# A change to a kernel

A Trainium2 kernel in raw Bass. Each change is traced through the code before it is run; then its result is given, and at the end why.

## The inputs

The reference program's inputs, by name, type and shape:

~~~text
x: float32 [6250, 128]
src: int32 [100000]
dst: int32 [100000]
edge_attr_4: float32 [100000, 4]
edge_attr_64: float32 [100000, 64]
edge_attr_8: float32 [100000, 8]
edge_weight: float32 [100000]
node_vec1: float32 [6250, 1]
L0_gnn_W: float32 [128, 128]
L0_gnn_gamma: float32 [128]
L0_gnn_beta: float32 [128]
L1_gnn_W_msg: float32 [128, 128]
L1_gnn_b_msg: float32 [128]
L1_gnn_W_upd: float32 [128, 128]
L1_gnn_b_upd: float32 [128]
L2_gnn_w1: float32 [320, 128]
L2_gnn_b1: float32 [128]
L2_gnn_w2: float32 [128, 128]
L2_gnn_b2: float32 [128]
L2_gnn_wg: float32 [320, 128]
L2_gnn_bg: float32 [128]
L2_gnn_wu: float32 [256, 128]
L2_gnn_bu: float32 [128]
L3_gnn_w_lin1_s: float32 [32, 32]
L3_gnn_w_lin1_v: float32 [32, 32]
L3_gnn_fc_w1: float32 [8, 64]
L3_gnn_fc_w2: float32 [64, 128]
L3_gnn_w_lin2_s: float32 [64, 32]
L3_gnn_w_lin2_v: float32 [64, 32]
~~~

## The kernel

This version passes the check below. Parts that the changes do not touch are left out, as marked.

~~~python
from contextlib import ExitStack
import concourse.bass as bass
from concourse import mybir
ALU = mybir.AluOpType
ACT = mybir.ActivationFunctionType
F32 = mybir.dt.float32
I32 = mybir.dt.int32
BF16 = mybir.dt.bfloat16
AX = mybir.AxisListType
P = 128
N = 6250
E = 100000
D = 128
NB = (N + P - 1) // P
NBT = NB + 1
ROWS = (E + P - 1) // P
EPAD = ROWS * P
RING = 16
GROUP = RING // 2
CHUNKS = (ROWS + NB - 1 + P - 1) // P
ITEMS = (ROWS + NB - 1 + RING - 1) // RING * RING
# ... lines 22 to 35 left out
QUADS = ITEMS // 4
ROWS4 = (ROWS + 3) // 4
LAST4 = ROWS - 4 * (ROWS4 - 1)
# ... lines 39 to 43 left out
def gnn_layers(nc, x, src, dst, edge_attr_4, edge_attr_64, edge_attr_8, edge_weight,
               W0, gamma, beta, Wmsg, bmsg, Wupd, bupd, w1, b1, w2, b2, wg, bg, wu, bu,
               wl1s, wl1v, fc1, fc2, wl2s, wl2v, out):
    with ExitStack() as ctx:
        ctx.enter_context(nc.allow_non_contiguous_dma(reason="single columns and interleaved weights, once each"))
        def sb(name, shape, dt=F32):
            return ctx.enter_context(nc.sbuf_tensor(name, shape, dt))
        def sem(name):
            return ctx.enter_context(nc.semaphore(name))
        def dram(name, shape, dt=F32):
            return nc.dram_tensor(name, shape, dt, kind="Internal").ap()
# ... lines 55 to 61 stand in the diff
                 dram("table2", [NBT * P, 256]), dram("table3", [NBT * P, 128])]
        x_and_big = sb("x_and_big", [P, NBT * D + BIGW])
        X = x_and_big[:, 0:NBT * D].rearrange("p (b f) -> p b f", f=D)
        big = x_and_big[:, NBT * D:NBT * D + BIGW]
        Tz = big[:, 0:NBT * 128].rearrange("p (b f) -> p b f", f=128)
        acc = [big[:, 0:NBT * 128].rearrange("p (b f) -> p b f", f=128),
               big[:, 0:NBT * 129].rearrange("p (b f) -> p b f", f=129),
               big[:, 0:NBT * 128].rearrange("p (b f) -> p b f", f=128),
# ... lines 70 to 78 left out
        ident, ones, iota = sb("ident", [P, P]), sb("ones", [P, P]), sb("iota", [P, P])
# ... lines 80 to 86 left out
        WPQ, We2, w2s, wus = sb("WPQ", [P, 512]), sb("We2", [P, 256]), sb("w2s", [P, P]), sb("wus", [P, 2, P])
# ... lines 88 to 93 left out
        def view(at, shape):
            n = 1
            for d in shape:
                n *= d
            assert at + n <= WORK
            v = work[:, at:at + n]
            if len(shape) == 2:
                return v.rearrange("p (a b) -> p a b", b=shape[1])
            if len(shape) == 3:
                return v.rearrange("p (a b c) -> p a b c", b=shape[1], c=shape[2])
            return v
        pre_s, sg = view(0, [4, 256]), view(1024, [8, 256])
        sil, silT = view(3072, [4, 128]), view(3584, [4, 128])
        msg, ohT = view(4096, [4, L3W]), view(5376, [4, 128])
        a12 = view(6400, [RING, 12])
        w_it, to_spare = view(5888, [META]), view(1024 + 2048, [META])
        gam, bet, bn = view(6784, [D]), view(6912, [D]), view(0, [4, D])
        pre2, sg2 = view(0, [4, 256]), view(1024, [2, 4, 128])
# ... lines 112 to 118 stand in the diff
        fc2q = fc_both[:, 256:512]
        pr3 = view(1152, [2048]).rearrange("p (s j c t f) -> p s j c t f", s=2, j=4, c=2, t=4)
        tmp3 = view(4608, [256]).rearrange("p (j t f) -> p j t f", j=4, t=2)
        sum3 = view(4864, [128]).rearrange("p (j f) -> p j f", j=4)
        src_row = view(6144, [META]).bitcast(I32)
        G1 = big[:, NBT * 129:NBT * 129 + RING1 * 129].rearrange("p (r f) -> p r f", f=129)
        m_row = big[:, 8 * META:9 * META].bitcast(I32)
        aT3, hid3 = view(0, [2, 128]), view(256, [2, 256])
        a8q, a4q = view(768, [8, 4, 8]), view(1024, [8, 4, 4])
        xn, hT, aT = view(0, [2, 4, P]), view(1024, [2, 512]), view(2048, [2, 1024])
        an, su = view(4096, [2, 4, P]), view(5120, [2, 512])
# ... lines 130 to 157 left out
        bank = [psum[:, i * 512:(i + 1) * 512] for i in range(8)]
        w3 = psum[:, 2 * 512 + 256:3 * 512 + 256].rearrange("p (j c f) -> p j c f", j=4, f=MUL)
        phase_end = sem("phase_end")
        inputs_in, weights_in, const_ready, kept = sem("inputs_in"), sem("weights_in"), sem("const_ready"), sem("kept")
        dve_step = sem("dve_step")
        counts_ready, starts_ready, plan_ready = sem("counts_ready"), sem("starts_ready"), sem("plan_ready")
        blk_count, sign_count, blocks_ready, blocks_out = sem("blk_count"), sem("sign_count"), sem("blocks_ready"), sem("blocks_out")
        small_copied, a64_copied, tails_in, tail_ready = sem("small_copied"), sem("a64_copied"), sem("tails_in"), sem("tail_ready")
        sort_in, sort_out = [sem(f"sort_in{k}") for k in range(2)], [sem(f"sort_out{k}") for k in range(2)]
        sort_base, sort_bin = sem("sort_base"), sem("sort_bin")
        sort_rank, sort_pos, sort_go = sem("sort_rank"), sem("sort_pos"), sem("sort_go")
        meta_rows, meta_rel, meta_T, meta_out = sem("meta_rows"), sem("meta_rel"), sem("meta_T"), sem("meta_out")
        gate = sem("gate")
        attr_in = [sem(f"attr_in{k}") for k in range(RING)]
# ... lines 172 to 180 stand in the diff
        def Phase(name, names):
            return {n: sem(f"{name}_{n}") for n in names.split()}
        scattered = [sem(f"scattered{k}") for k in range(COPIES)]
        sums_in, SUMS_BEFORE = attr_in[8:13], 16 * (ITEMS // RING)
        EDGE = [Phase("l0", "idx_ready oh_ready t_done ev_done row_done w_done same_ready dup_done spare_done sum_done out_ready"),
                Phase("l1", "oh_ready agg_done acc_done t_done ev_done e_done e_ready"),
                Phase("l2", "oh_ready t_done ev_done eg_done pre_done add_done sil_done gate_done "
                            "t2_done ev2_done m_done msg_done agg_done acc_done"),
                Phase("l3", "oh_ready t_done ev_done h_done hid_done w_done "
                            "prod_done vec_done es_done agg_done acc_done")]
        pre = Phase("pre", "ln_ready rstd_ready scaled_ready xn_ready x_added t_done tT_ready mm_done evac q_hi q_rest q_mid q_done")
# ... lines 192 to 200 left out
        def held(eng, s, value):
            eng.wait_ge(s, value)
            eng.sem_inc(gate, 1)
# ... lines 204 to 219 left out
        def quad_steps(eng, depth, top, body, turn):
            for k in range(8):
                if k % 4 == 0:
                    top(4 * k)
                body(k, k, lambda lag: k >= lag)
            with eng.Fori(8, QUADS, turn) as q:
                for k in range(turn):
                    if k % 4 == 0:
                        top(q * 4 + 4 * k)
                    body(q + k, k, lambda lag: True)
            for k in range(depth):
                if k % 4 == 0:
                    top(ITEMS + 4 * k)
                body(QUADS + k, k, lambda lag: k < lag)
        def row_steps(eng, turn, depth, top, body):
            for q in range(16):
# ... lines 236 to 242 stand in the diff
                        top(q * 4 + 4 * k)
                    body(q + k, k, lambda lag: True, lambda lag: True)
            for q in range(whole, depth):
                if q % 4 == 0:
                    top(4 * q)
                body(q, q % 16, lambda lag: q - lag < ROWS4, lambda lag: q - lag < QUADS)
        def upto(value, most):
            return min(value, most) if isinstance(value, int) else value
        def landed(each, ring, q, k, lag):
            if isinstance(q, int):
                return each * ((q - lag) // ring + 1)
            return (q - k) * (each // ring) + each * ((k - lag) // ring + 1)
# ... lines 255 to 272 left out
        row = lambda v: v.rearrange("(a n) -> a n", a=1)
# ... lines 274 to 292 left out
        def _(sp):
# ... lines 294 to 320 left out
            def load_attributes(layer):
                ph = EDGE[layer]
                freed = ph["dup_done"]
                regs = [sp.alloc_register(f"row{layer}_{k}") for k in range(RING)]
                def top(turn):
                    sp.load(regs, row_row[0:1, bass.ds(turn + LEAD, RING)])
                def load(k, turn):
                    r = sp.snap(regs[k], min_val=0, max_val=ROWS - 1)
                    sp.dma_start(src_b[:, k, :], e_src[bass.ds(r * P, P), :].rearrange("e o -> (o e)").partition_broadcast(P)
                                 ).then_inc(attr_in[k], 16)
                half = sp.value_load(copy_to[0:1, 0:1], min_val=0, max_val=EPAD)
                def copy(at, n):
                    for to, of in ((e_a64, edge_attr_64), (e_a8, edge_attr_8), (e_a4, edge_attr_4)):
                        even = lambda a: a.rearrange("e k -> (e k)").rearrange("(q c) -> q c", q=16 if n == FIRST else P)
                        sp.dma_start(even(to[bass.ds(half + at, n), :]),
                                     even(of[bass.ds(at, n) if not isinstance(at, int) else slice(at, at + n), :])).then_inc(a64_copied, 16)
                top(0)
                for k in range(RING):
                    load(k, 0)
                copy(0, FIRST)
                with sp.Fori(RING, ITEMS - RING + 1, RING) as turn:
                    copy((turn - RING) * (PIECE // RING) + FIRST, PIECE)
                    top(turn)
                    for k in range(RING):
                        held(sp, freed, turn + (k - RING + 1))
# ... lines 346 to 376 stand in the diff
                    if row(8):
                        held(sp, ph["vec_done"], 3 * q - 21)
                        held(sp, ph["es_done"], 2 * q - 14)
                    n = LAST4 if isinstance(q, int) and q == ROWS4 - 1 else 4
                    at_rows = slice(q * 4 * P, q * 4 * P + n * P) if isinstance(q, int) else bass.ds(q * (4 * P), 4 * P)
                    for to, of in ((a8q, e_a8), (a4q, e_a4)):
                        sp.dma_start(to[:, k % 8, 0:n, :], of[at_rows, :].rearrange("(j p) f -> p j f", p=P)).then_inc(attr3[k % 8], 16)
                row_steps(sp, 16, ROWS4, lambda item: None, body)
# ... lines 385 to 390 left out
            for layer in range(4):
# ... lines 392 to 415 left out
                if layer == 3:
                    sp.dma_start(X[:, KEEP:NBT, :], x_keep).then_inc(kept, 16)
                    stores_out = 0
                    for i, b, n in batches(3):
                        sp.wait_ge(POST[3]["final"], i + 1)
                        whole = min(b + n, NB - 1) - b
                        if whole > 0:
                            sp.dma_start(out[b * P:(b + whole) * P, :].rearrange("(b p) d -> p b d", p=P),
                                         X[:, b:b + whole, :]).then_inc(out_done, 16)
# ... lines 425 to 442 left out
        def _(pool):
# ... lines 444 to 455 left out
            g.memset(ident[:], 0.0).then_inc(const_ready, 1)
# ... lines 457 to 535 left out
            whole = ROWS // P
            pool.wait_ge(tail_ready, 3)
            pool.dma_start(m_r[:, 0:whole * P].rearrange("p (c e) -> p c e", e=P),
                           rows128(e_src)[0:whole * P, :].rearrange("(c p) e -> p c e", p=P)).then_inc(meta_rows, 16)
            pool.dma_start(m_r[0:ROWS - whole * P, whole * P:META], rows128(e_src)[whole * P:ROWS, :]).then_inc(meta_rows, 16)
# ... lines 541 to 556 left out
            for k in range(COPIES):
                pool.wait_ge(scattered[k], 16 * (ITEMS // COPIES + 1))
# ... lines 559 to 564 left out
            for layer in range(1, 4):
# ... lines 566 to 575 left out
                for n in range(ITEMS if layer == 2 else ROWS):
# ... lines 577 to 580 left out
                    pool.indirect_dma_start(to, None, tab,
                                            bass.IndirectOffsetOnAxis(ap=of[:, n:n + 1], axis=0)).then_inc(quad_in[n // 4 % 4], 16)
# ... lines 583 to 585 left out
        def _(pe):
# ... lines 587 to 591 left out
            for k in range(3):
                mm = t.transpose(bank[7][:, k * P:(k + 1) * P], wraw[:, k, :], ident[:])
            mm.then_inc(meta_T, 1)
            m_f = big[:, 3 * META:7 * META]
            pe.wait_ge(meta_rel, 1)
            for q in range(4 * CHUNKS):
# ... lines 598 to 600 left out
                t.transpose(bank[1 + b][:, 0:P], m_f[:, q * P:(q + 1) * P], ident[:]).then_inc(meta_T, 1)
            for c in range(CHUNKS):
# ... lines 603 to 605 left out
                mm = t.transpose(bank[2][0:1, (c % 4) * P:(c % 4 + 1) * P] if c < 4 else bank[3][0:1, (c % 4) * P:(c % 4 + 1) * P],
                                 it_a[:, c:c + 1], ident[:])
            mm.then_inc(meta_T, 1)
            barrier(pe)
            def node_tables(layer):
                u, count = batches_before(layer), len(batches(layer))
                Wt = [W0T, WmT, WPQ, Wl1][layer][:]
                for i, b, n in batches(layer) + [(count, 0, 0)]:
                    if i < count:
# ... lines 615 to 617 left out
                        for j in range(n):
                            mm = t.transpose(bank[i % 2][:, j * P:(j + 1) * P], xn[:, i % 2, j, :], ident[:])
                        mm.then_inc(pre["t_done"], 1)
                    if i >= 1:
# ... lines 622 to 627 left out
                        for at_bank, c, wid, bias in parts:
# ... lines 629 to 632 left out
                                t.matmul(to[:, 0:m * wid], ones_b[0:3, :], repeat(bias, m), start=True, stop=False)
                            for j in range(m):
                                mm = t.matmul(to[:, j * wid:(j + 1) * wid], hT[:, o, j * P:(j + 1) * P], Wt[:, c:c + wid],
                                              start=bias is None, stop=bias is None or j == m - 1)
                        mm.then_inc(pre["mm_done"], 1)
                barrier(pe)
            def edges1():
                ph, wid = EDGE[1], acc[1].shape[2]
# ... lines 641 to 670 stand in the diff
                            slot = pe.snap(regs[k % 4 * 4 + j], min_val=0, max_val=ROWS - 1) % RING1
# ... lines 672 to 677 stand in the diff
                ph = EDGE[0]
                regs = [pe.alloc_register(f"zblk{k}") for k in range(RING)]
                def top(turn):
                    pe.load(regs, blk_row[0:1, bass.ds(turn + (LEAD - 4), RING)])
                def body(n, k, turn, live):
                    if live(1):
                        s = (k - 1) % RING
                        if live(1 + 2):
                            pe.wait_ge(ph["ev_done"], n - 1 - 1)
                        pe.wait_ge(ph["oh_ready"], n - 1 + 1)
                        t.transpose(bank[s % 2][:, 0:P], oh[:, s, :], ident[:]).then_inc(ph["t_done"], 1)
                    if live(4):
                        s = (k - 4) % RING
                        if live(4 + 2):
                            pe.wait_ge(ph["w_done"], n - 4 - 1)
                        pe.wait_ge(ph["ev_done"], n - 4 + 1)
                        b = pe.snap(regs[k], min_val=0, max_val=NB)
                        t.matmul(bank[2 + s % 2][:, 0:P], ohT[:, s % 4, :], at(Tz, b), start=True, stop=True).then_inc(ph["row_done"], 1)
                    if live(5):
                        s = (k - 5) % RING
                        if live(5 + 2):
                            pe.wait_ge(ph["out_ready"], n - 5 - 1)
                        pe.wait_ge(ph["same_ready"], n - 5 + 1)
                        pe.wait_ge(ph["w_done"], n - 5 + 1)
                        t.matmul(bank[4 + s % 2][:, 0:P], same[:, s % 4, :], scaled[:, s % 4, :], start=True, stop=True).then_inc(ph["sum_done"], 1)
                edge_steps(pe, 5, top, body)
                barrier(pe)
            def edges2():
                ph = EDGE[2]
                regs = [pe.alloc_register(f"qblk{k}") for k in range(RING)]
                def top(item):
                    pe.load(regs, blk_row[0:1, bass.ds(item + (LEAD - 4), RING)])
                def body(q, k, live):
                    if live(1):
                        pe.wait_ge(ph["ev_done"], q)
                        if live(2):
                            pe.wait_ge(ph["add_done"], q - 1)
                        for j in range(4):
                            b = pe.snap(regs[k % 4 * 4 + j], min_val=0, max_val=NB)
                            for piece in range(3):
                                mm = t.matmul(bank[1 + j // 2][:, j % 2 * 256:j % 2 * 256 + 256], ohT2[:, j, :],
                                              Qp[:, bass.ds(b, 1), piece * 256:(piece + 1) * 256].rearrange("p o f -> p (o f)"),
                                              start=(piece == 0), stop=(piece == 2))
                        mm.then_inc(ph["pre_done"], 1)
                    if live(2):
# ... lines 723 to 725 left out
                        for j in range(4):
                            mm = t.transpose(bank[3][:, j * P:(j + 1) * P], sil2[:, j, :], ident[:])
                        mm.then_inc(ph["t2_done"], 1)
                    if live(0):
                        pe.wait_ge(ph["oh_ready"], q + 1)
                        if live(1):
                            pe.wait_ge(ph["ev_done"], q)
                        for j in range(4):
                            mm = t.transpose(bank[0][:, j * P:(j + 1) * P], oh[:, k % 4 * 4 + j, :], ident[:])
                        mm.then_inc(ph["t_done"], 1)
                    if live(2):
# ... lines 737 to 740 left out
                        for j in range(4):
                            mm = t.matmul(bank[5][:, j * P:(j + 1) * P], silT2[:, j, :], w2s[:], start=False, stop=(j == 3))
                        mm.then_inc(ph["m_done"], 1)
                    if live(3):
# ... lines 745 to 747 left out
                        for j in range(4):
                            mm = t.matmul(bank[6 + (k - 3) % 2][:, j * P:(j + 1) * P], oh[:, (k - 3) % 4 * 4 + j, :],
                                          msg2[:, (k - 3) % 2, j, :], start=True, stop=True)
                        mm.then_inc(ph["agg_done"], 1)
                quad_steps(pe, 3, top, body, 4)
                barrier(pe)
            def edges3():
                ph = EDGE[3]
                pe.wait_ge(fc_ready, 1)
                regs = [pe.alloc_register(f"mrow_{k}") for k in range(RING)]
                def top(item):
                    pe.load(regs, row_row[0:1, bass.ds(item + (LEAD - 16), RING)])
                def body(q, k, row, item):
                    if row(1):
                        if row(2):
                            pe.wait_ge(ph["hid_done"], q - 1)
                        pe.wait_ge(ph["ev_done"], q)
                        for h in range(2):
                            mm = t.matmul(bank[1][:, h * P:(h + 1) * P], fc1q[:, h, :], aT3[0:32, (k - 1) % 2, :], start=True, stop=True)
                        mm.then_inc(ph["h_done"], 1)
# ... lines 768 to 774 stand in the diff
                        pe.wait_ge(ph["vec_done"], upto(3 * q - 9, 3 * ROWS4))
                        pe.wait_ge(ph["es_done"], upto(2 * q - 6, 2 * ROWS4))
                        if item(6):
                            pe.wait_ge(ph["acc_done"], 4 * q - 20)
                        for j in range(4):
                            slot = pe.snap(regs[k % 4 * 4 + j], min_val=0, max_val=ROWS - 1) % RING3
                            mm = t.matmul(bank[4 + k % 2 * 2 + j // 2][:, j % 2 * 256:j % 2 * 256 + 256], oh[:, k % 4 * 4 + j, :],
                                          at(msg3, slot), start=True, stop=True)
                        mm.then_inc(ph["agg_done"], 1)
                    if row(2):
                        if row(3):
                            pe.wait_ge(ph["prod_done"], q - 2)
                        pe.wait_ge(ph["hid_done"], q - 1)
                        for j in (0, 2, 1, 3):
                            h = j // 2 * 64
                            mm = t.matmul(w3[:, j, :, :].rearrange("p c f -> p (c f)"),
                                          hid3[h:h + 64, k % 2, j % 2 * P:j % 2 * P + P], fc2q[h:h + 64, 2 * h:2 * h + P], start=True, stop=True)
                        mm.then_inc(ph["w_done"], 1)
                row_steps(pe, 16, QUADS + 4, top, body)
                barrier(pe)
            def node_updates(layer):
                ph, count = POST[layer], len(batches(1))
                bias = {1: bias3[:, BR_UPD:BR_UPD + P], 2: bias3[:, BR_BU:BR_BU + P], 3: None}[layer]
                for i, b, n in batches(1) + [(count, 0, 0)]:
                    if i < count:
# ... lines 800 to 804 left out
                        for j in range(n):
                            of = {1: [acc[1][:, b + j, 0:P]], 2: [xn[:, i % 2, j, :], an[:, i % 2, j, :]],
                                  3: [acc[3][:, b + j, 0:P], acc[3][:, b + j, P:2 * P]]}[layer]
                            for q, from_ in enumerate(of):
                                mm = t.transpose(bank[i % 2 + 2 * q][:, j * P:(j + 1) * P], from_, ident[:])
                        mm.then_inc(ph["t_done"], 1)
                    if i >= 1:
# ... lines 812 to 819 left out
                        for j in range(m):
                            for q, w in enumerate(weights):
                                of = (hT if layer == 2 and q == 0 else aT)[:, o, (q if layer == 3 else 0) * 512 + j * P:(q if layer == 3 else 0) * 512 + (j + 1) * P]
                                mm = t.matmul(to[:, j * P:(j + 1) * P], of, w, start=(bias is None and q == 0),
                                              stop=(q == len(weights) - 1 and (bias is None or j == m - 1)))
                        mm.then_inc(ph["mm_done"], 1)
                barrier(pe)
            def batch_sums():
                ph = POST[0]
                for which, (ready, done) in enumerate((("total_done", "mean_sum"), ("squared", "var_sum"))):
                    for c in range(5):
# ... lines 831 to 835 left out
                        for lo, n, rows in parts:
                            mm = t.matmul(bank[which][:, 0:n], ones[0:rows, :], big[0:rows, at0 + lo:at0 + lo + n],
                                          start=(c == 0 and lo == 0), stop=(c == 4 and lo == 1024))
                    mm.then_inc(ph[done], 1)
# ... lines 840 to 848 left out
        def _(act):
# ... lines 850 to 862 left out
            def node_tables(layer):
# ... lines 864 to 867 left out
                for i, b, n in batches(layer) + [(count, 0, 0), (count + 1, 0, 0)]:
                    if i < count:
                        act.wait_ge(pre["t_done"], u + i + 1)
# ... lines 871 to 873 left out
                    if 2 <= i:
                        o, (_, b, m) = i % 2, batches(layer)[i - 2]
                        act.wait_ge(pre["mm_done"], u + i - 1)
                        if layer == 2:
                            a.activation(Qp[:, b:b + m, 0:256], bank[4 + o][:, 0:m * 256].rearrange("p (b f) -> p b f", f=256),
                                         ACT.Copy).then_inc(pre["q_hi"], 1)
                        if layer and stores(layer, o, i - 2):
                            act.wait_ge(stored[o], 16 * stores(layer, o, i - 2))
                        to = out_s[:, o, 0:m * wid] if layer else flat3(Tz[:, b:b + m, :])
                        a.activation(to, bank[2 + o][:, 0:m * wid], func).then_inc(pre["evac"], 1)
# ... lines 884 to 904 stand in the diff
                def body(n, k, turn, live):
                    if live(2):
                        s = (k - 2) % RING
                        act.wait_ge(ph["t_done"], n - 2 + 1)
                        if live(2 + 4):
                            act.wait_ge(ph["row_done"], n - 2 - 3)
                        a.activation(ohT[:, s % 4, :], bank[s % 2][:, 0:P], ACT.Copy).then_inc(ph["ev_done"], 1)
                    if live(4):
                        s = (k - 4) % RING
                        act.wait_ge(ph["row_done"], n - 4 + 1)
                        if live(4 + 4):
                            act.wait_ge(ph["sum_done"], n - 4 - 3)
                        a.activation(scaled[:, s % 4, :], bank[2 + s % 2][:, 0:P], ACT.Copy,
                                     scale=w_it[:, bass.ds(n - 4, 1)]).then_inc(ph["w_done"], 1)
                edge_steps(act, 4, lambda turn: None, body)
                barrier(act)
            def edges2():
                ph = EDGE[2]
                def body(q, k, live):
                    if live(2):
                        act.wait_ge(ph["t2_done"], q - 1)
                        if live(3):
                            act.wait_ge(ph["m_done"], q - 2)
                        a.activation(silT2.rearrange("p a b -> p (a b)"), bank[3][:, :], ACT.Copy).then_inc(ph["ev2_done"], 1)
                    if live(1):
                        act.wait_ge(ph["add_done"], q)
                        if live(2):
                            act.wait_ge(ph["t2_done"], q - 1)
                        a.activation(sil2, pre2[:, :, 0:P], ACT.Silu).then_inc(ph["sil_done"], 1)
                        if live(3):
                            act.wait_ge(ph["msg_done"], q - 2)
                        a.activation(sg2[:, (k - 1) % 2, :, :], pre2[:, :, P:2 * P], ACT.Tanh, scale=0.5).then_inc(ph["gate_done"], 1)
                    if live(0):
                        act.wait_ge(ph["t_done"], q + 1)
                        if live(1):
                            act.wait_ge(ph["pre_done"], q)
                        a.activation(ohT2.rearrange("p a b -> p (a b)"), bank[0][:, :], ACT.Copy).then_inc(ph["ev_done"], 1)
                quad_steps(act, 2, lambda item: None, body, 4)
                barrier(act)
            def edges3():
                ph = EDGE[3]
                def body(q, k, row, item):
                    if row(0):
                        act.wait_ge(ph["t_done"], q + 1)
                        if row(2):
                            act.wait_ge(ph["h_done"], q - 1)
                        a.activation(aT3[0:32, k % 2, :], bank[0][0:32, 0:P], ACT.Copy).then_inc(ph["ev_done"], 1)
                    if row(1):
                        act.wait_ge(ph["h_done"], q)
                        if row(3):
                            act.wait_ge(ph["w_done"], q - 2)
                        a.activation(hid3[:, (k - 1) % 2, :], bank[1][:, 0:256], ACT.Silu, scale=float(8 ** -0.5)).then_inc(ph["hid_done"], 1)
                    if row(3):
                        act.wait_ge(ph["prod_done"], q - 2)
                        if row(7):
                            act.wait_ge(ph["agg_done"], q - 5)
                        o = k - 3
                        for j in range(4):
                            last = a.activation(msg3[:, o % 16 * 4 + j, P:P + 64], pr3[:, o % 2, j, 1, 0:2, :].rearrange("p t f -> p (t f)"),
                                                ACT.Copy, scale=a4q[:, o % 8, j, 1:2])
                        last.then_inc(ph["es_done"], 1)
                        for j in range(4):
                            last = a.activation(msg3[:, o % 16 * 4 + j, 0:P], pr3[:, o % 2, j, 0, :, :].rearrange("p t f -> p (t f)"),
                                                ACT.Copy, scale=a4q[:, o % 8, j, 0:1])
                        last.then_inc(ph["es_done"], 1)
                row_steps(act, 16, ROWS4 + 3, lambda item: None, body)
                barrier(act)
            def node_updates(layer):
# ... lines 973 to 975 left out
                def scaled_sums(i, b, n):
                    if i >= 2:
                        act.wait_ge(ph["t_done"], i - 1)
# ... lines 979 to 983 left out
                for i, b, n in batches(1) + [(count, 0, 0), (count + 1, 0, 0)]:
                    if layer == 2 and i + 1 < count:
                        scaled_sums(*batches(1)[i + 1])
                    if i < count:
                        act.wait_ge(ph["t_done"], i + 1)
                        if i >= 2:
                            act.wait_ge(ph["mm_done"], i - 1)
                        if layer == 2:
                            a.activation(hT[:, i % 2, 0:n * P], bank[i % 2][:, 0:n * P], ACT.Relu)
                            a.activation(aT[:, i % 2, 0:n * P], bank[2 + i % 2][:, 0:n * P], ACT.Copy).then_inc(ph["tT_ready"], 1)
                        elif layer == 3:
                            a.activation(aT[:, i % 2, 0:n * P], bank[i % 2][:, 0:n * P], ACT.Copy)
                            a.activation(aT[:, i % 2, 512:512 + n * P], bank[2 + i % 2][:, 0:n * P], ACT.Copy).then_inc(ph["tT_ready"], 1)
                        else:
                            a.activation(aT[:, i % 2, 0:n * P], bank[i % 2][:, 0:n * P], ACT.Copy).then_inc(ph["tT_ready"], 1)
# ... lines 999 to 1020 left out
        def _(dve):
# ... lines 1022 to 1158 left out
            def node_tables(layer):
# ... lines 1160 to 1197 left out
                for i, b, n in batches(layer) + [(count, 0, 0), (count + 1, 0, 0), (count + 2, 0, 0)]:
# ... lines 1199 to 1203 left out
                    if i < count:
                        if i >= 2:
                            dve.wait_ge(pre["t_done"], u + i - 1)
# ... lines 1207 to 1221 left out
            def add_item(layer, reg, ps, before):
                b = dve.snap(reg, min_val=0, max_val=NB)
                to = at(acc[layer], b)
                if before is not None:
                    dve.wait_ge(EDGE[layer]["acc_done"], before)
                v.tensor_tensor(to, ps, to, ALU.add).then_inc(EDGE[layer]["acc_done"], 1)
            def edges1():
                ph, wid = EDGE[1], acc[1].shape[2]
                regs = block_regs(1)
                def top(item):
                    dve.load(regs, blk_row[0:1, bass.ds(item + (LEAD - 8), RING)])
                def body(q, k, live):
                    if live(0):
                        if live(4):
                            dve.wait_ge(ph["agg_done"], q - 3)
                        onehot4(ph, q, k)
                    if live(2):
                        dve.wait_ge(ph["agg_done"], q - 1)
                        for j in range(4):
                            add_item(1, regs[k % 4 * 4 + j], bank[k % 2 * 2 + j // 2][:, j % 2 * wid:(j % 2 + 1) * wid], 4 * q - 8 + j if live(3) or j else None)
                quad_steps(dve, 2, top, body, 4)
                barrier(dve)
            def edges0():
# ... lines 1245 to 1247 left out
                def body(n, k, turn, live):
                    if live(0):
                        if live(RING):
                            dve.wait_ge(ph["t_done"], n - RING + 1)
                        v.tensor_scalar(oh[:, k, :], iota[:], rel_it[:, bass.ds(n, 1)], None,
                                        ALU.is_equal).then_inc(ph["oh_ready"], 1)
                    if live(1):
                        s = (k - 1) % RING
                        dve.wait_ge(attr_in[s], dma_value(16, A_BEFORE[0], turn, k, 1))
# ... lines 1257 to 1260 left out
                    if live(6):
                        s = (k - 6) % RING
                        dve.wait_ge(ph["sum_done"], n - 6 + 1)
                        if live(6 + RING):
                            dve.wait_ge(scattered[s % COPIES], turn * (16 // COPIES) + 16 * ((k - 6) // COPIES - 1))
# ... lines 1266 to 1279 left out
                    if k % GROUP == 1 and (not isinstance(n, int) or 1 < n <= ITEMS + 1):
# ... lines 1281 to 1286 left out
                        v.tensor_tensor(idx[:, cols], spare[:, cols], src_it[:, bass.ds(n - GROUP - 1, GROUP)],
                                        ALU.add).then_inc(ph["idx_ready"], 1)
                edge_steps(dve, 6, lambda turn: None, body)
                barrier(dve)
            def edges2():
                ph = EDGE[2]
                regs = block_regs(2)
                def top(item):
                    dve.load(regs, blk_row[0:1, bass.ds(item + (LEAD - 16), RING)])
                def body(q, k, live):
                    def add(j):
# ... lines 1298 to 1304 stand in the diff
                                        ALU.add).then_inc(ph["eg_done"], 1)
                    if live(4):
                        dve.wait_ge(ph["agg_done"], q - 3)
                        add(0)
                    if isinstance(q, int) and q == 0:
                        onehot4(ph, 0, 0)
                    if live(1):
                        dve.wait_ge(ph["pre_done"], q)
                        dve.wait_ge(ph["eg_done"], q)
                        if live(2):
                            dve.wait_ge(ph["gate_done"], q - 1)
                        for j in range(2):
                            last = v.tensor_tensor(pre2[:, 2 * j:2 * j + 2, :], bank[1 + j][:, :].rearrange("p (a f) -> p a f", f=256),
                                                   E2[:, (k - 1) % 2, 2 * j:2 * j + 2, :], ALU.add)
                        last.then_inc(ph["add_done"], 1)
                    if live(4):
                        add(1)
                    if live(0):
                        with_products(q, k)
                    if live(4):
                        add(2)
                    if live(2):
                        dve.wait_ge(ph["m_done"], q - 1)
                        dve.wait_ge(ph["gate_done"], q - 1)
                        v.scalar_tensor_tensor(out=msg2[:, k % 2, :, :], in0=sg2[:, k % 2, :, :], scalar=1.0,
                                               in1=bank[5][:, :].rearrange("p (a f) -> p a f", f=P),
                                               op0=ALU.add, op1=ALU.mult).then_inc(ph["msg_done"], 1)
                    if live(4):
                        add(3)
                    if live(0) and not (isinstance(q, int) and q == QUADS - 1):
                        if live(3):
                            dve.wait_ge(ph["agg_done"], q - 2)
                        onehot4(ph, q + 1, k + 1)
                quad_steps(dve, 4, top, body, 4)
                barrier(dve)
            def edges3():
                ph = EDGE[3]
                regs = block_regs(3)
                dve.wait_ge(fc_in, 96)
                v.tensor_scalar(fc2q, fc2q, float(SILU_NORM / 8.0), None, ALU.mult).then_inc(fc_ready, 1)
                def top(item):
                    dve.load(regs, blk_row[0:1, bass.ds(item + (LEAD - 20), RING)])
                def body(q, k, row, item):
# ... lines 1348 to 1359 left out
                    if row(3):
                        dve.wait_ge(ph["w_done"], q - 2)
                        dve.wait_ge(quad_in[o % 4], QUAD_BEFORE[3][o % 4] + landed(64, 4, q, k % 4, 3) - (16 * (4 - LAST4) if isinstance(q, int) and q == ROWS4 + 2 else 0))
# ... lines 1363 to 1393 left out
            def node_updates(layer):
# ... lines 1395 to 1415 left out
                for i in range(count + lag + 1):
# ... lines 1417 to 1419 left out
                    if layer == 2 and i < count:
                        _, b, n = batches(1)[i]
                        if i >= 2:
                            dve.wait_ge(ph["t_done"], i - 1)
# ... lines 1424 to 1501 left out
~~~

## The check

Each version is built for the chip and then run in the instruction-level simulator with its race detector on. The run must end, and the outputs must be finite and agree with the reference within bounds. A version can fail by a data race, a semaphore race, a deadlock, NaN or inf, wrong values, a read of memory that it has not written, or a refusal by the build. The simulator fills memory that was never written with NaN and refuses most reads of bytes that still belong to an earlier tile. The race detector takes semaphore waits and drains, with what follows from them, as order. Queue order serves between TensorE's matmuls and transposes, except in the row-tile case below; on another engine it does not order a compute instruction's write after an earlier compute instruction's read, whatever the distance. It also counts as data races, when nothing orders them, two engines on one PSUM bank and 32-partition quadrant, reads included; two matmuls from different row tiles of one tiling mode into one bank and quadrant; and two Pool instructions in which different Q7 cores both read or both write the same 16 partitions, the cores being counted from each operand's start partition. A wait on an engine's compute instruction covers its earlier compute instructions. Most reads of SBUF or PSUM bytes last written under another tensor's name are refused, padding included.

## Change 1, to the kernel above

~~~diff
--- before.py
+++ after.py
@@ -55,7 +55,7 @@
         e_src, e_dst, e_w = dram("e_src", [EPAD, 1], I32), dram("e_dst", [EPAD, 1], I32), dram("e_w", [EPAD, 1])
         e_a4, e_a8, e_a64 = dram("e_a4", [2 * EPAD, 4]), dram("e_a8", [2 * EPAD, 8]), dram("e_a64", [2 * EPAD, 64])
         row_cols, x_keep = dram("row_cols", [P, META], I32), dram("x_keep", [P, NBT - KEEP, D])
-        e_pre = dram("e_pre", [QUADS + 4, P, 4, 256])
+        e_pre = dram("e_pre", [4 * ROWS4 + 8, P, 256])
         blk_f, blk_i, bin_next = dram("blk_f", [E, 1]), dram("blk_i", [E, 1], I32), dram("bin_next", [64, 1])
         sums = [dram(f"sums{k}", [(NBT + 1) * P, 128]) for k in range(COPIES)]
         table = [None, dram("table1", [NBT * P, 128]),
@@ -112,7 +112,7 @@
         sil2, silT2, msg2 = view(2048, [4, 128]), view(2560, [4, 128]), view(3072, [2, 4, 128])
         ohT2 = view(4096, [256]).bitcast(BF16).rearrange("p (a b) -> p a b", b=128)
         E2 = view(4992, [2, 4, 256])
-        a64, eT1, E1 = view(0, [8, 64]), view(512, [2, 2, P]), view(1024, [2, 4, 256])
+        a64, eT1, E1 = view(3072, [16, 64]), view(512, [2, 2, P]), view(1024, [2, 4, 256])
         msg3 = x_and_big[:, KEEP * D:NBT * (D + L3W)].rearrange("p (r f) -> p r f", f=L3W)
         fc_both = view(4096, [512])
         fc1q = fc_both[0:32, 0:256].rearrange("p (a b) -> p a b", b=P)
@@ -172,9 +172,9 @@
         quad_in, QUAD_BEFORE = [sem(f"quad_in{k}") for k in range(4)], [None, 4 * [0]] + [
             [64 * (QUADS // 4) * q + 16 * sum(min(4, ROWS - 4 * g) for g in range(k, ROWS4, 4)) for k in range(4)] for q in range(2)]
         e_out, e_back = [sem(f"e_out{k}") for k in range(2)], [sem(f"e_back{k}") for k in range(2)]
-        attr3, ATTR3_BEFORE = attr_in[0:8], 16 * (ITEMS // RING)
+        attr1, ATTR1_BEFORE = attr_in[0:4], 16 * (ITEMS // RING)
+        attr3, ATTR3_BEFORE = attr_in[0:8], 4 * [ATTR1_BEFORE + 16 * (ROWS4 // 4)] + 4 * [16 * (ITEMS // RING)]
         fc_zero, fc_in, fc_ready = sem("fc_zero"), sem("fc_in"), sem("fc_ready")
-        attr2 = [sem(f"attr2_{k}") for k in range(2)]
         bias_split, bias_in = sem("bias_split"), sem("bias_in")
         stored = [sem(f"stored{k}") for k in range(2)]
         out_done = sem("out_done")
@@ -236,7 +236,7 @@
                 if q % 4 == 0:
                     top(4 * q)
                 body(q, q, lambda lag: q >= lag, lambda lag: q >= lag)
-            whole = ROWS4 // turn * turn
+            whole = (ROWS4 - 1) // turn * turn
             with eng.Fori(16, whole, turn) as q:
                 for k in range(turn):
                     if k % 4 == 0:
@@ -346,31 +346,33 @@
                         load(k, turn)
             def edge_products():
                 ph = EDGE[1]
+                def body(q, k, row, item):
+                    if row(0):
+                        if row(4):
+                            held(sp, ph["t_done"], q - 3)
+                        n = LAST4 if isinstance(q, int) and q == ROWS4 - 1 else 4
+                        at_rows = slice(q * 4 * P, q * 4 * P + n * P) if isinstance(q, int) else bass.ds(q * (4 * P), 4 * P)
+                        sp.dma_start(a64[:, k % 4 * 4:k % 4 * 4 + n, :],
+                                     e_a64[at_rows, :].rearrange("(j p) f -> p j f", p=P)).then_inc(attr1[k % 4], 16)
+                    if row(2):
+                        held(sp, ph["e_ready"], q - 1)
+                        at_rows = slice(4 * q - 8, 4 * q - 4) if isinstance(q, int) else bass.ds(q * 4 - 8, 4)
+                        sp.dma_start(e_pre[at_rows, :, :].rearrange("j p f -> p j f"), E1[:, k % 2, :, :]).then_inc(e_out[k % 2], 16)
+                row_steps(sp, 4, ROWS4 + 2, lambda item: None, body)
+                for k in range(2):
+                    sp.wait_ge(e_out[k], 16 * (ROWS4 // 2))
+            def load_products():
+                ph = EDGE[2]
                 regs = [sp.alloc_register(f"erow_{k}") for k in range(RING)]
                 def top(item):
                     sp.load(regs, row_row[0:1, bass.ds(item + LEAD, RING)])
                 def body(q, k, live):
-                    if live(0):
-                        if live(2):
-                            held(sp, ph["t_done"], q - 1)
-                        for j in range(4):
-                            r = sp.snap(regs[k % 4 * 4 + j], min_val=0, max_val=ROWS - 1)
-                            sp.dma_start(a64[:, k % 2 * 4 + j, :], e_a64[bass.ds(r * P, P), :]).then_inc(attr2[k % 2], 16)
-                    if live(2):
-                        held(sp, ph["e_ready"], q - 1)
-                        sp.dma_start(e_pre[bass.ds(q - 2, 1), :, :, :].rearrange("o p j f -> p (o j f)"),
-                                     E1[:, k % 2, :, :].rearrange("p j f -> p (j f)")).then_inc(e_out[k % 2], 16)
-                quad_steps(sp, 2, top, body, 4)
-                for k in range(2):
-                    sp.wait_ge(e_out[k], 16 * (QUADS // 2))
-            def load_products():
-                ph = EDGE[2]
-                def body(q, k, live):
                     if live(2):
                         held(sp, ph["add_done"], q - 1)
-                    sp.dma_start(E2[:, k % 2, :, :].rearrange("p j f -> p (j f)"),
-                                 e_pre[bass.ds(q, 1) if not isinstance(q, int) else slice(q, q + 1), :, :, :].rearrange("o p j f -> p (o j f)")).then_inc(e_back[k % 2], 16)
-                quad_steps(sp, 0, lambda item: None, body, 4)
+                    for j in range(4):
+                        r = sp.snap(regs[k % 4 * 4 + j], min_val=0, max_val=ROWS - 1)
+                        sp.dma_start(E2[:, k % 2, j, :], e_pre[bass.ds(r, 1), :, :].rearrange("o p f -> p (o f)")).then_inc(e_back[k % 2], 16)
+                quad_steps(sp, 0, top, body, 4)
             def load_small_rows():
                 ph = EDGE[3]
                 def body(q, k, row, item):
@@ -641,30 +643,13 @@
                 regs = [pe.alloc_register(f"grow_{k}") for k in range(RING)]
                 def top(item):
                     pe.load(regs, row_row[0:1, bass.ds(item + (LEAD - 4), RING)])
-                def body(q, k, row, live):
-                    if live(1):
-                        pe.wait_ge(ph["ev_done"], q)
-                        if live(2):
-                            pe.wait_ge(ph["e_ready"], q - 1)
-                        for j in range(4):
-                            h = 64 * (j % 2)
-                            mm = t.matmul(bank[5 + j % 2][:, j // 2 * 256:j // 2 * 256 + 256], eT1[h:h + 64, (k - 1) % 2, j // 2, :],
-                                          We2[h:h + 64, :], start=True, stop=True)
-                        mm.then_inc(ph["e_done"], 1)
-                    if live(0):
-                        pe.wait_ge(attr2[k % 2], landed(64, 2, q, k, 0))
-                        if live(1):
-                            pe.wait_ge(ph["ev_done"], q)
-                        for j in range(2):
-                            mm = t.transpose(bank[4][:, j * P:(j + 1) * P],
-                                             a64[:, k % 2 * 4 + 2 * j:k % 2 * 4 + 2 * j + 2, :].rearrange("p a f -> p (a f)"), ident[:])
-                        mm.then_inc(ph["t_done"], 1)
-                    if live(1):
+                def body(q, k, row, item):
+                    if item(1):
                         o = (k - 1) % 2
                         if row(1):
                             short = 16 * (4 - LAST4) if isinstance(q, int) and q == ROWS4 else 0
                             pe.wait_ge(quad_in[(k - 1) % 4], landed(64, 4, q, k % 4, 1) - short)
-                        if live(1 + 2):
+                        if item(1 + 2):
                             pe.wait_ge(ph["acc_done"], 4 * q - 8)
                         pe.wait_ge(ph["oh_ready"], q)
                         for j in range(4):
@@ -672,6 +657,23 @@
                             mm = t.matmul(bank[2 * o + j // 2][:, j % 2 * wid:(j % 2 + 1) * wid], oh[:, (k - 1) % 4 * 4 + j, :],
                                           at(G1, slot), start=True, stop=True)
                         mm.then_inc(ph["agg_done"], 1)
+                    if row(0):
+                        pe.wait_ge(attr1[k % 4], landed(16, 4, q, k % 4, 0) + ATTR1_BEFORE)
+                        if row(2):
+                            pe.wait_ge(ph["ev_done"], q - 1)
+                        for j in range(2):
+                            mm = t.transpose(bank[4 + k % 2 * 3][:, j * P:(j + 1) * P],
+                                             a64[:, k % 4 * 4 + 2 * j:k % 4 * 4 + 2 * j + 2, :].rearrange("p a f -> p (a f)"), ident[:])
+                        mm.then_inc(ph["t_done"], 1)
+                    if row(1):
+                        pe.wait_ge(ph["ev_done"], q)
+                        if row(2):
+                            pe.wait_ge(ph["e_ready"], q - 1)
+                        for j in range(4):
+                            h = 64 * (j % 2)
+                            mm = t.matmul(bank[5 + j % 2][:, j // 2 * 256:j // 2 * 256 + 256], eT1[h:h + 64, (k - 1) % 2, j // 2, :],
+                                          We2[h:h + 64, :], start=True, stop=True)
+                        mm.then_inc(ph["e_done"], 1)
                 row_steps(pe, 4, QUADS + 1, top, body)
                 barrier(pe)
             def edges0():
@@ -768,7 +770,7 @@
                     if row(0):
                         if row(1):
                             pe.wait_ge(ph["ev_done"], q)
-                        pe.wait_ge(attr3[k % 8], landed(32, 8, q, k % 8, 0) + ATTR3_BEFORE)
+                        pe.wait_ge(attr3[k % 8], landed(32, 8, q, k % 8, 0) + ATTR3_BEFORE[k % 8])
                         t.transpose(bank[0][0:32, 0:P], a8q[:, k % 8, :, :].rearrange("p a f -> p (a f)"), ident[:]).then_inc(ph["t_done"], 1)
                     if item(4):
                         pe.wait_ge(ph["oh_ready"], q - 3)
@@ -884,21 +886,21 @@
                 barrier(act)
             def edges1():
                 ph = EDGE[1]
-                def body(q, k, live):
-                    if live(0):
+                def body(q, k, row, item):
+                    if row(0):
                         act.wait_ge(ph["t_done"], q + 1)
-                        if live(2):
+                        if row(2):
                             act.wait_ge(ph["e_done"], q - 1)
-                        a.activation(eT1[:, k % 2, :, :].rearrange("p a b -> p (a b)"), bank[4][:, 0:256], ACT.Copy).then_inc(ph["ev_done"], 1)
-                    if live(1):
+                        a.activation(eT1[:, k % 2, :, :].rearrange("p a b -> p (a b)"), bank[4 + k % 2 * 3][:, 0:256], ACT.Copy).then_inc(ph["ev_done"], 1)
+                    if row(1):
                         o = (k - 1) % 2
                         act.wait_ge(ph["e_done"], q)
-                        if live(3):
+                        if row(3):
                             act.wait_ge(e_out[o], landed(16, 2, q, k, 3))
                         for h in range(2):
                             last = a.activation(E1[:, o, h::2, :], bank[5 + h][:, :].rearrange("p (a f) -> p a f", f=256), ACT.Copy)
                         last.then_inc(ph["e_ready"], 1)
-                quad_steps(act, 1, lambda item: None, body, 4)
+                row_steps(act, 4, ROWS4 + 1, lambda item: None, body)
                 barrier(act)
             def edges0():
                 ph = EDGE[0]
@@ -1298,7 +1300,7 @@
                         add_item(2, regs[k % 4 * 4 + j], bank[6 + k % 2][:, j * P:(j + 1) * P],
                                  4 * q - 16 + j if live(5) or j else None)
                     def with_products(q, k):
-                        dve.wait_ge(e_back[k % 2], landed(16, 2, q, k, 0))
+                        dve.wait_ge(e_back[k % 2], landed(64, 2, q, k, 0))
                         dve.wait_ge(quad_in[k % 4], QUAD_BEFORE[2][k % 4] + landed(64, 4, q, k, 0))
                         to = E2[:, k % 2, :, :].rearrange("p j f -> p (j f)")
                         v.tensor_tensor(to, to, G[:, k % 4 * 4:k % 4 * 4 + 4, :].rearrange("p j f -> p (j f)"),
~~~

### Trace

1. The hunks, in order.
 - `e_pre` becomes `[4 * ROWS4 + 8, P, 256]`.
 - `a64` moves to `view(3072, [16, 64])`.
 - `attr2` goes. `attr1` is `attr_in[0:4]`, and `ATTR3_BEFORE` becomes a list of eight.
 - In `row_steps`, `whole` changes.
 - SP `edge_products` goes over rows, and `load_products` picks rows by register.
 - PE `edges1`: aggregation comes first, and transposes alternate banks 4 and 7.
 - PE `edges3` indexes `ATTR3_BEFORE[k % 8]`.
 - ACT `edges1` goes over rows.
 - DVE `with_products` waits in units of 64.

2. Constants: NB=49, ROWS=782, ITEMS=832, QUADS=208, ROWS4=196, LAST4=2. `e_pre` has 792 rows. SP stores group g=q-2 to rows 4g..4g+3, so the last (q=197) writes 780..783. Layer 2 reads r up to 781, and groups 0..195 cover it. Rows 782 and 783 are written and never read.

3. `whole`: for turn 4 it is 195//4*4=192 where it was 196; for turn 16 it stays 192. Python steps then begin at q=192 with k=q%16=0, so ring positions continue. Group 195 is now a Python integer, which the `q == ROWS4 - 1` test on SP needs. The gather wait on PE with `short` is at q=196, also an integer: 64*49-32, matching two gathers in the last group.

4. SP loads, first trips: q=0..3 fill slots 0..15 of `a64`. At q=4, `held(sp, ph["t_done"], q - 3)` waits for 1, so group 0 has been transposed before slot 0 is overwritten. Middle: q=100 waits for 97, group 96, same slot. Last: q=195 loads two tiles at slots 12 and 13, source rows 99840..100096, exactly EPAD. Are slots 14 and 15 unwritten? Group 191 filled them and was waited for, so they hold finite old rows. Transposing them feeds only `e_pre` rows 782 and 783.

5. Semaphore counts on `attr1`. Layer 0 issues `load(k, 0)` and one per turn from 16 to 816, 52 each, or 832 = `ATTR1_BEFORE`. PE at q=0 waits for 848; at q=100 for 832+16*26; at q=195 for 832+16*49=1616. In the loop `landed(16, 4, q, k % 4, 0)` gives (q-k)*4+16, the same. Can two loads share one semaphore in flight? The load of q needs the transpose of q-4, which needed that load's full count. Closed.

6. `ATTR3_BEFORE`: 832+16*49=1616 for indices 0..3, 832 for 4..7. Groups 0..195 over four semaphores give 49 each, so this agrees. `sums_in` is `attr_in[8:13]`, untouched.

7. PSUM on PE. Group q transposes into bank 4 or 7, after `ev_done` reaches q-1, which is group q-2, the previous user. ACT reads `bank[4 + k % 2 * 3]` with the same parity. Aggregation uses banks 0..3 and products use 5 and 6, so bank 7 is free within this phase; the `barrier(pe)` lines bound it. The 64-row matmuls keep h=0 in bank 5 and h=64 in bank 6, so no bank mixes row tiles. ACT has left 5 and 6 by `e_ready` at q-1.

8. `eT1` slots: ACT writes slot k%2 after `e_done` q-1, so the matmul of group q-2 has read it. PE reads after `ev_done` q. `E1`: ACT at q writes group q-1 after `landed(16, 2, q, k, 3)`. At q=3 that is 16 on `e_out[0]`, group 0's store, which SP issues at q=2. At q=4 in loop form it would be 8*4-16=16, and the integer form gives 16. At q=196 it is 16*97 on `e_out[1]`, the store of group 193. All right.

9. Can the new order on PE deadlock? PE step q needs `acc_done` 4q-8, given by DVE at step q from `agg_done` q-1, which PE raised at step q-1. It needs `oh_ready` q, which DVE gives at step q-1 after `agg_done` q-4. Next it needs `ev_done` q-1 and q, given by ACT at q-2 and q-1. ACT step q-1 needs `t_done` q and `e_done` q-1, both from PE step q-1. `e_ready` q-1 comes from ACT step q-1, and its wait on the store of group q-4 needs SP step q-2, which needs only `e_ready` q-3 and `t_done` q-5. No cycle.

10. Totals at the end. `t_done`, `ev_done`, `e_done` and `e_ready` all reach 196; SP's last `held` wants 196 at q=197. PE `item(1)` runs q=1..208, giving `agg_done` 208, which DVE `quad_steps` needs. SP waits for 16*98=1568 on each `e_out`, exactly 98 stores each. The Trainium skill's DMA page says queue placement does not order a dependent DMA and only the full semaphore does; these waits provide that before any layer-2 read.

11. `load_products`: `top(4q)` loads 16 rows from `row_row` at LEAD+4q, and `regs[k % 4 * 4 + j]` is item 4q+j. These are the rows that formerly selected `e_a64`, so the product is the same per item. Four DMAs of 16 raise `e_back[k % 2]` by 64 per group; DVE waits for 64*(q//2+1), last 64*104. At q≥2 `add_done` q-1 frees the slot, group q-2. `row_row` must still be live in layer 2; PE reads it in `edges3` too, so it survives.

12. New place of `a64`: words 3072..4095. `E1` ends at 3072, `eT1` lies in 512..1023, and `view(4096, ...)` starts after. Does something persistent live there? `to_spare` covers 3072..3967. In layer 1 `aT` slot 1 (3072..3583) is overwritten by the node update, and layer 2's `msg2` covers all of it, so nothing is kept past layer 1. Whether a table staging buffer lies there while SP starts is in lines left out; the old `a64` overlapped `xn` at words 0..511, so an early start would already have been harmful, which points to a barrier on SP.

13. Operand legality: the `j p f -> p j f` store keeps partitions in dim 0 on the SBUF side, and `E1` and `E2` are float32 like `e_pre`. All references to `attr2` in the printed lines are gone. The copy wait for `e_a64` lies in left-out lines; the set of rows read is the same.

14. Weighing: no count, slot or bank disagrees. The riskiest access is the row-indexed read of `e_pre`, closed by `sp.wait_ge(e_out[k], 16 * (ROWS4 // 2))`. The `a64` move at the start of layer 1 rests partly on unseen lines. The forecast is a pass.

Verdict before the run: it passes the check (chance of passing: 84 in 100).

### Result

The version passed the check. It also gave the right result on a Trainium2 chip.

## Why change 1 passed

A near version produced NaN or inf:

~~~text
NonfiniteError: e_a64 has 16384 nan elements, 50%
~~~

From that version to this one:

~~~diff
--- before.py
+++ after.py
@@ -237,5 +237,5 @@
                     top(4 * q)
                 body(q, q, lambda lag: q >= lag, lambda lag: q >= lag)
-            whole = ROWS4 // turn * turn
+            whole = (ROWS4 - 1) // turn * turn
             with eng.Fori(16, whole, turn) as q:
                 for k in range(turn):
~~~

The last group of attribute rows was the easiest place to break. ROWS is 782, ROWS4 is 196 and LAST4 is 2, so group 195 has two tiles. SP shortens its load only through `n = LAST4 if isinstance(q, int) and q == ROWS4 - 1 else 4`, which needs a Python integer. With `whole = (ROWS4 - 1) // turn * turn` and turn 4, the hardware loop ends at 192. Group 195 then reads `e_a64` rows 99840 to 100095, exactly up to EPAD.

In the near version `ROWS4 // turn * turn` is 196. Group 195 falls in the `Fori`, `isinstance` is false, and four tiles are read: rows 99840 to 100351. `e_a64` has `2 * EPAD` rows, so this stays in bounds. The last 256 rows times 64 give 16384 elements, half of the 32768 read, as in "16384 nan elements, 50%". That these rows had not been written is likely; the message gives only a count. For turn 16 both formulas give 192.

The kernel before the change also had 196, but its SP loads from `e_a64` took row numbers from registers bounded by `max_val=ROWS - 1`. The deciding rule comes from the code; the checker's NaN fill exposes its breach.

The trace in hindsight. Step 3 decided it: `whole` drops from 196 to 192, "which the `q == ROWS4 - 1` test on SP needs", and step 4 gives the exact end at EPAD. Step 9 is false where it says `acc_done` 4q-8 is "given by DVE at step q from `agg_done` q-1". DVE step q-1 raises the count to 4q-8, after `agg_done` q-2; step q raises it to 4q-4. The absence of a cycle stands. Step 12 rested on left-out lines and on a guess at an SP barrier, step 13 on left-out lines for the `e_a64` copy wait, and step 11 inferred that `row_row` survives. The pass settles these doubts for the simulator's check.

To carry over. When a load is regrouped into fixed-size blocks with a shorter last one, check that the last block's index is a Python integer wherever the shortening tests `isinstance(q, int)`, and compare the full-size read with the rows written, not with the buffer's size.
